# A change to a kernel

A Trainium2 kernel in Tile for eight cores. Each change is traced through the code before it is run; then its result is given, and at the end why.

## The inputs

From the reference program:

~~~python
kernel_name = 'mk_flamingo_gated_d1_seqx_r4_6d0349'
~~~

The reference program's inputs, by name, type and shape, before any split over the cores:

~~~text
x: bfloat16 [4, 512, 256]
ctx_1024: bfloat16 [4, 1024, 256]
g_xattn: bfloat16 [1]
g_ffn: bfloat16 [1]
L0_xattn_Wq: bfloat16 [256, 256]
L0_xattn_bq: bfloat16 [256]
L0_xattn_Wk: bfloat16 [256, 256]
L0_xattn_bk: bfloat16 [256]
L0_xattn_Wv: bfloat16 [256, 256]
L0_xattn_bv: bfloat16 [256]
L0_xattn_Wo: bfloat16 [256, 256]
L0_xattn_bo: bfloat16 [256]
L0_ffn_gate_w: bfloat16 [256, 8]
L0_ffn_gate_b: bfloat16 [8]
L0_ffn_sw1: bfloat16 [1, 256, 512]
L0_ffn_sb1: bfloat16 [1, 512]
L0_ffn_sw2: bfloat16 [1, 256, 256]
L0_ffn_sb2: bfloat16 [1, 256]
L0_ffn_rw1: bfloat16 [8, 256, 512]
L0_ffn_rb1: bfloat16 [8, 512]
L0_ffn_rw2: bfloat16 [8, 256, 256]
L0_ffn_rb2: bfloat16 [8, 256]
~~~

## The kernel

This version passes the check below.

~~~python
import numpy as np
import concourse.bass as bass
from concourse import mybir
from concourse.libnrt import (
    PhysicalAddress,
    get_dma_mask_from_physical,
    logical_to_physical_core_id,
)
BF = mybir.dt.bfloat16
FP = mybir.dt.float32
FR = mybir.dt.float32r
HF = mybir.dt.float16
AF = mybir.ActivationFunctionType
ALU = mybir.AluOpType
P = 128
NE = 9
def input_shard_spec():
    return {
        "x": (("core_a", "core_b"), "hbm", None),
        "ctx_1024": (("core_a", "core_b"), None, None),
    }
def kernel(tc, ins, outs):
    nc = tc.nc
    out = outs[0].rearrange("b s d -> (b s) d")
    with (
        tc.tile_pool(name="const", bufs=1) as cp,
        tc.tile_pool(name="work", bufs=2) as wp,
        tc.tile_pool(name="ptp", bufs=3) as ptp,
        tc.tile_pool(name="ps_s", bufs=2, space=bass.MemoryType.PSUM) as ps_s,
        tc.tile_pool(name="ps_o", bufs=1, space=bass.MemoryType.PSUM) as ps_o,
        tc.tile_pool(name="ps_w", bufs=3, space=bass.MemoryType.PSUM) as ps_w,
    ):
        with tc.manual_schedule():
            body(tc, nc, ins, out, cp, wp, ptp, ps_s, ps_o, ps_w)
def body(tc, nc, ins, out, cp, wp, ptp, ps_s, ps_o, ps_w):
    def bank(shape, dt=FP):
        return ps_w.tile(shape, dt, tag="w", name="w")
    def const(shape, dt, name):
        return cp.tile(shape, dt, name=name)
    row = lambda n: ins[n].rearrange("(a b) -> a b", a=1)
    half = lambda n: ins[n].rearrange("(c p) d -> p c d", p=P)
    x_sb = const([P, 2, 256], BF, "x_sb")
    ctx = const([P, 8, 256], BF, "ctx")
    wn = {n: const([P, 2, 256], BF, "wn_" + n) for n in ("Wk", "Wq", "Wv", "Wo")}
    xs = ins["x"][0].rearrange("(h p) d -> p h d", p=P)
    cs = ins["ctx_1024"][0].rearrange("(k p) d -> p k d", p=P)
    nc.sync.dma_start(out=x_sb[:, 0, :], in_=xs[:, 0, :])
    nc.scalar.dma_start(out=wn["Wk"][:], in_=half("L0_xattn_Wk"))
    nc.sync.dma_start(out=ctx[:, 0:2, :], in_=cs[:, 0:2, :])
    nc.scalar.dma_start(out=wn["Wq"][:], in_=half("L0_xattn_Wq"))
    nc.sync.dma_start(out=ctx[:, 2:4, :], in_=cs[:, 2:4, :])
    nc.sync.dma_start(out=ctx[:, 4:8, :], in_=cs[:, 4:8, :])
    nc.sync.dma_start(out=wn["Wv"][:], in_=half("L0_xattn_Wv"))
    nc.sync.dma_start(out=x_sb[:, 1, :], in_=xs[:, 1, :])
    nc.sync.dma_start(out=wn["Wo"][:], in_=half("L0_xattn_Wo"))
    nc.scalar.preload_act_table(AF.Exp)
    ident32 = const([P, P], FP, "ident32")
    ident = const([P, P], BF, "ident")
    identh = const([P, P], HF, "identh")
    hm = const([P, 8], FP, "hm")
    nc.gpsimd.memset(ident32[:], 1.0)
    nc.gpsimd.affine_select(out=ident32[:], in_=ident32[:], compare_op=ALU.is_equal, fill=0.0, base=0, pattern=[[-1, P]], channel_multiplier=1)
    brow = const([P, 3, 256], BF, "brow")
    nc.vector.memset(brow[:], 0.0)
    nc.gpsimd.dma_start(out=brow[0:1, 0, :], in_=row("L0_xattn_bq"))
    nc.gpsimd.dma_start(out=brow[0:1, 1, :], in_=row("L0_xattn_bv"))
    nc.gpsimd.memset(hm[:], 1.0)
    nc.gpsimd.affine_select(out=hm[:], in_=hm[:], compare_op=ALU.is_ge, fill=0.0, base=0, pattern=[[-16, 8]], channel_multiplier=1)
    nc.gpsimd.affine_select(out=hm[:], in_=hm[:], compare_op=ALU.is_ge, fill=0.0, base=15, pattern=[[16, 8]], channel_multiplier=-1)
    mhalf = const([P, 2], FP, "mhalf")
    nc.vector.memset(mhalf[:], -0.5)
    ebase = const([P, 8], FP, "ebase")
    nc.vector.memset(ebase[:], float(np.e))
    nc.vector.tensor_copy(ident[:], ident32[:])
    nc.vector.tensor_copy(identh[:], ident32[:])
    V = const([P, 8, 16, 17], BF, "V")
    nc.vector.memset(V[:, :, :, 16:17], 1.0)
    b1_pad = const([P, 512], BF, "b1_pad")
    b2_pad = const([P, 256], BF, "b2_pad")
    nc.vector.memset(b1_pad[:], 0.0)
    nc.vector.memset(b2_pad[:], 0.0)
    one0 = lambda n: ident[:, 0:1].to_broadcast([P, n])
    gts = const([P, 2], BF, "gts")
    gateb = const([P, 8], BF, "gateb")
    gatew = const([P, 2, 8], BF, "gatew")
    w1 = const([P, 2, NE, 512], BF, "w1")
    w2 = const([P, 2, NE, 256], BF, "w2")
    nc.sync.dma_start(out=brow[0:1, 2, :], in_=row("L0_xattn_bo"))
    nc.sync.dma_start(out=gts[:, 0:1], in_=row("g_xattn").to_broadcast([P, 1]))
    nc.sync.dma_start(out=gts[:, 1:2], in_=row("g_ffn").to_broadcast([P, 1]))
    nc.sync.dma_start(out=gateb[:], in_=row("L0_ffn_gate_b").to_broadcast([P, 8]))
    nc.sync.dma_start(out=gatew[:], in_=ins["L0_ffn_gate_w"].rearrange("(c p) e -> p c e", p=P))
    nc.sync.dma_start(out=b1_pad[0:8, :], in_=ins["L0_ffn_rb1"][:, :])
    nc.sync.dma_start(out=b1_pad[8:9, :], in_=ins["L0_ffn_sb1"][:, :])
    nc.sync.dma_start(out=b2_pad[0:8, :], in_=ins["L0_ffn_rb2"][:, :])
    nc.sync.dma_start(out=b2_pad[8:9, :], in_=ins["L0_ffn_sb2"][:, :])
    for c in range(2):
        nc.sync.dma_start(out=w1[:, c, 8, :], in_=ins["L0_ffn_sw1"][0][c * P:(c + 1) * P, :])
    for c in range(2):
        nc.sync.dma_start(out=w1[:, c, 0:8, :], in_=ins["L0_ffn_rw1"][:, c * P:(c + 1) * P, :].rearrange("e p f -> p e f"))
    for c in range(2):
        nc.sync.dma_start(out=w2[:, c, 8, :], in_=ins["L0_ffn_sw2"][0][c * P:(c + 1) * P, :])
        nc.sync.dma_start(out=w2[:, c, 0:8, :], in_=ins["L0_ffn_rw2"][:, c * P:(c + 1) * P, :].rearrange("e p f -> p e f"))
    def norm(src, dst):
        st = wp.tile([P, 6], FP, tag="st", name="st")
        mv = wp.tile([P, 2], FP, tag="mv", name="mv")
        ve = wp.tile([P, 1], FP, tag="ve", name="ve")
        rs = wp.tile([P, 1], FP, tag="rs", name="rs")
        nc.vector.bn_stats(st[:], src)
        nc.vector.bn_aggr(mv[:], st[:])
        nc.vector.tensor_scalar(ve[:], mv[:, 1:2], 1e-5, None, op0=ALU.add)
        nc.gpsimd.tensor_tensor(rs[:], ve[:], mhalf[:, 0:1], op=ALU.pow)
        nc.vector.tensor_scalar(dst, src, mv[:, 0:1], rs[:], op0=ALU.subtract, op1=ALU.mult)
    wT = {n: const([P, 2, 256], BF, "wT_" + n) for n in ("Wk", "Wq", "Wv")}
    woR = const([P, 2, 256], FR, "woR")
    ctxT = const([P, 2, 1024], BF, "ctxT")
    KT = const([P, 2, 1024], BF, "KT")
    QT = const([P, 2, 2, P], BF, "QT")
    QX = const([P, 2, 2, 8, P], BF, "QX")
    xn = const([P, 2, 256], HF, "xn")
    xnT = const([P, 2, 2, P], HF, "xnT")
    def t_weight(n, copy):
        pt = bank([P, 2, 256], BF)
        for o in range(2):
            for c in range(2):
                nc.tensor.transpose(pt[:, c, o * P:(o + 1) * P], wn[n][:, o, c * P:(c + 1) * P], ident[:])
        copy(wT[n][:] if n in wT else woR[:], pt[:])
    def t_ctx(k0, k1, copies):
        n = (k1 - k0) * P
        for c in range(2):
            pt = bank([P, n], BF)
            for k in range(k0, k1):
                nc.tensor.transpose(pt[:, (k - k0) * P:(k - k0 + 1) * P], ctx[:, k, c * P:(c + 1) * P], ident[:])
            copies[c](ctxT[:, c, k0 * P:k1 * P], pt[:])
    def t_x(h):
        norm(x_sb[:, h, :], xn[:, h, :])
    def t_x2(h):
        pt = bank([P, 2, P], HF)
        for c in range(2):
            nc.tensor.transpose(pt[:, c, :], xn[:, h, c * P:(c + 1) * P], identh[:])
        nc.vector.tensor_copy(xnT[:, h, :, :], pt[:])
    def proj_k(m, k0, k1, copy):
        n = (k1 - k0) * P
        pk = bank([P, n])
        for c in range(2):
            nc.tensor.matmul(pk[:], lhsT=wT["Wk"][:, c, m * P:(m + 1) * P], rhs=ctxT[:, c, k0 * P:k1 * P], start=c == 0, stop=c == 1)
        copy(KT[:, m, k0 * P:k1 * P], pk[:])
    def proj_q(m, hv):
        pq = bank([P, P])
        nc.tensor.matmul(pq[:], lhsT=brow[:, 0, m * P:(m + 1) * P], rhs=one0(P), start=True, stop=False)
        for c in range(2):
            nc.tensor.matmul(pq[:], lhsT=wT["Wq"][:, c, m * P:(m + 1) * P], rhs=xnT[:, hv, c, :], start=False, stop=c == 1)
        nc.vector.tensor_copy(QT[:, m, hv, :], pq[:])
    def expand_q(m, hv, hs, act=()):
        for h in hs:
            if h in act:
                nc.scalar.activation(QX[:, m, hv, h, :], QT[:, m, hv, :], AF.Copy, scale=hm[:, h:h + 1])
            else:
                nc.vector.tensor_scalar(QX[:, m, hv, h, :], QT[:, m, hv, :], hm[:, h:h + 1], None, op0=ALU.mult)
    def proj_v(k2, copy):
        pv = bank([P, 2, 256])
        for i in range(2):
            kt = 2 * k2 + i
            nc.tensor.matmul(pv[:, i, :], lhsT=one0(P), rhs=brow[:, 1, :], start=True, stop=False)
            for c in range(2):
                nc.tensor.matmul(pv[:, i, :], lhsT=ctxT[:, c, kt * P:(kt + 1) * P], rhs=wT["Wv"][:, c, :], start=False, stop=c == 1)
        copy(
            V[:, 2 * k2:2 * k2 + 2, :, 0:16].rearrange("p a h d -> p (a h) d"),
            pv[:].rearrange("p a (h d) -> p (a h) d", d=16))
    def order(g):
        hv, r = divmod(g, 16)
        m, r = divmod(r, 8)
        ktp, hq = divmod(r, 2)
        return hv, m, ktp, hq
    Sb, Pb, Ob = {}, {}, {}
    def score(g):
        hv, m, ktp, hq = order(g)
        S = Sb[g] = ps_s.tile([P, 2, 4, P], FP, tag="S", name="S")
        for i in range(2):
            kt = 2 * ktp + i
            nc.tensor.matmul(S[:, i, :, :], lhsT=KT[:, m, kt * P:(kt + 1) * P], rhs=QX[:, m, hv, 4 * hq:4 * hq + 4, :], start=True, stop=True)
    def expo(g):
        Pb[g] = ptp.tile([P, 2, 4, P], BF, tag="pt", name="pt")
        nc.scalar.activation(Pb[g][:], Sb.pop(g)[:], AF.Exp, scale=0.25)
    def pv(g):
        hv, m, ktp, hq = order(g)
        if g % 16 == 0:
            Ob[hv] = ps_o.tile([P, 16, 17], FP, tag="O", name="O")
        O, pt = Ob[hv], Pb.pop(g)
        for i in range(2):
            kt = 2 * ktp + i
            for h in range(4):
                head = m * 8 + hq * 4 + h
                first = g % 16 == 0 and i == 0 and h == 0
                nc.tensor.matmul(O[:, head, :], lhsT=pt[:, i, h, :], rhs=V[:, kt, head, :], start=first, stop=kt == 7, skip_group_check=True)
    tg = const([P, 2], FP, "tg")
    D = [dict() for _ in range(2)]
    dv_copy = nc.vector.tensor_copy
    ac_copy = nc.scalar.copy
    def out_a(hv):
        O = Ob[hv]
        rc = wp.tile([P, 16], FP, tag="rc", name="rc")
        nc.vector.reciprocal(rc[:], O[:, :, 16])
        at = D[hv]["at"] = wp.tile([P, 16, 16], FP, tag="at", name="at")
        nc.vector.tensor_tensor(at[:], O[:, :, 0:16], rc[:].unsqueeze(2).to_broadcast([P, 16, 16]), op=ALU.mult)
    def out_b(hv):
        pa = bank([P, 2, P])
        for c in range(2):
            nc.tensor.transpose(pa[:, c, :], D[hv]["at"][:, 8 * c:8 * c + 8, :].rearrange("p h d -> p (h d)"), ident32[:])
        aT = D[hv]["aT"] = wp.tile([P, 2, P], FR, tag="aT", name="aT")
        (ac_copy if hv else dv_copy)(aT[:], pa[:])
    def out_c(hv):
        po = bank([P, 256])
        nc.tensor.matmul(po[:], lhsT=one0(P), rhs=brow[:, 2, :], start=True, stop=False)
        for c in range(2):
            nc.tensor.matmul(po[:], lhsT=D[hv]["aT"][:, c, :], rhs=woR[:, c, :], start=False, stop=c == 1)
        x1 = D[hv]["x1"] = wp.tile([P, 256], FP, tag="x1", name="x1")
        nc.vector.scalar_tensor_tensor(x1[:], po[:], tg[:, 0:1], x_sb[:, hv, :], op0=ALU.mult, op1=ALU.add)
        xn2 = D[hv]["xn2"] = wp.tile([P, 256], HF, tag="xn2", name="xn2")
        norm(x1[:], xn2[:])
    def out_d(hv):
        px = bank([P, 2, P], HF)
        for c in range(2):
            nc.tensor.transpose(px[:, c, :], D[hv]["xn2"][:, c * P:(c + 1) * P], identh[:])
        xT = D[hv]["xT"] = wp.tile([P, 2, P], HF, tag="xT", name="xT")
        (ac_copy if hv else dv_copy)(xT[:], px[:])
    def gate_a(hv):
        xT = D[hv]["xT"]
        pg = bank([P, 8])
        for c in range(2):
            nc.tensor.matmul(pg[:], lhsT=xT[:, c, :], rhs=gatew[:, c, :], start=c == 0, stop=c == 1)
        lg = wp.tile([P, 8], FP, tag="lg", name="lg")
        nc.vector.tensor_tensor(lg[:], pg[:], gateb[:], op=ALU.add)
        m8 = wp.tile([P, 8], FP, tag="m8", name="m8")
        nc.vector.max(m8[:], lg[:])
        ld = wp.tile([P, 8], FP, tag="ld", name="ld")
        nc.vector.tensor_scalar(ld[:], lg[:], m8[:, 0:1], None, op0=ALU.subtract)
        ex = wp.tile([P, 8], FP, tag="ex", name="ex")
        nc.gpsimd.tensor_tensor(ex[:], ebase[:], ld[:], op=ALU.pow)
        mk = wp.tile([P, 8], FP, tag="mk", name="mk")
        nc.vector.tensor_scalar(mk[:], lg[:], m8[:, 1:2], None, op0=ALU.is_ge)
        D[hv].update(ex=ex, mk=mk)
    def gate_b(hv):
        ex, mk = D[hv]["ex"], D[hv]["mk"]
        sm = wp.tile([P, 1], FP, tag="sm", name="sm")
        nc.vector.tensor_reduce(sm[:], ex[:], axis=mybir.AxisListType.X, op=ALU.add)
        rm = wp.tile([P, 1], FP, tag="rm", name="rm")
        nc.vector.reciprocal(rm[:], sm[:])
        cw = cws[hv]
        nc.vector.scalar_tensor_tensor(cw[:, 0:8], ex[:], rm[:], mk[:], op0=ALU.mult, op1=ALU.mult)
        cwB = D[hv]["cwB"] = wp.tile([P, 8, P], BF, tag="cwB", name="cwB")
        for q in range(2):
            pb = bank([P, 4, P])
            for e in range(4):
                nc.tensor.matmul(pb[:, e, :], lhsT=cw[:, 4 * q + e:4 * q + e + 1].to_broadcast([P, P]), rhs=ident[:], start=True, stop=True)
            (ac_copy if hv else dv_copy)(cwB[:, 4 * q:4 * q + 4, :], pb[:])
        pw = bank([NE, P], BF)
        nc.tensor.transpose(pw[:], cw[:], ident[:])
        nc.vector.tensor_copy(cwT[hv][0:NE, :], pw[:])
    cws = [const([P, NE], BF, "cw%d" % i) for i in range(2)]
    cwT = [const([P, P], BF, "cwT%d" % i) for i in range(2)]
    H = [const([P, NE, 2, P], BF, "H%d" % i) for i in range(2)]
    yo = [const([P, 256], BF, "yo%d" % i) for i in range(2)]
    def bias1(ab, e):
        for f in range(4):
            nc.tensor.matmul(ab[:, f, :], lhsT=b1_pad[:, f * P:(f + 1) * P], rhs=ident[:, e:e + 1].to_broadcast([P, P]), start=f == 0, stop=False, skip_group_check=True)
    def up(ab, e, hv):
        for f in range(4):
            for c in range(2):
                nc.tensor.matmul(ab[:, f, :], lhsT=w1[:, c, e, f * P:(f + 1) * P], rhs=D[hv]["xT"][:, c, :], start=False, stop=c == 1, skip_group_check=True)
    def act(ab, es, hv, silu):
        n = len(es)
        sg = wp.tile([P, n, 2, P], BF, tag="sg%d" % n, name="sg")
        if silu:
            nc.scalar.activation(sg[:], ab[:, :, 0:2, :], AF.Silu)
        else:
            th = wp.tile([P, n, 2, P], BF, tag="th%d" % n, name="th")
            nc.scalar.activation(th[:], ab[:, :, 0:2, :], AF.Tanh, scale=0.5)
            nc.gpsimd.tensor_scalar(sg[:], th[:], 0.5, 0.5, op0=ALU.mult, op1=ALU.add)
        for i, e in enumerate(es):
            if e < 8:
                cb = D[hv]["cwB"][:, e:e + 1, :].to_broadcast([P, 2, P])
                nc.vector.tensor_tensor(sg[:, i], sg[:, i], cb, op=ALU.mult)
        if not silu:
            ss = wp.tile([P, n, 2, P], BF, tag="ss%d" % n, name="ss")
            nc.vector.tensor_tensor(ss[:], ab[:, :, 0:2, :], sg[:], op=ALU.mult)
            sg = ss
        e0 = es[0]
        nc.vector.tensor_tensor(H[hv][:, e0:e0 + n], ab[:, :, 2:4, :], sg[:], op=ALU.mult)
    def expert(e, hv, silu):
        ab = bank([P, 1, 4, P])
        bias1(ab[:, 0], e)
        up(ab[:, 0], e, hv)
        act(ab, [e], hv, silu)
    def down(hv, es, y, last):
        for e in es:
            for f in range(2):
                nc.tensor.matmul(y[:], lhsT=H[hv][:, e, f, :], rhs=w2[:, f, e, :], start=False, stop=last and e == es[-1] and f == 1)
    def down_start(hv):
        y = D[hv]["y"] = bank([P, 256])
        nc.tensor.matmul(y[:], lhsT=cwT[hv][:], rhs=b2_pad[:], start=True, stop=False)
        return y
    def finish(hv):
        nc.vector.scalar_tensor_tensor(yo[hv][:], D[hv]["y"][:], tg[:, 1:2], D[hv]["x1"][:], op0=ALU.mult, op1=ALU.add)
    t_weight("Wk", ac_copy)
    t_x(0)
    t_ctx(0, 2, (ac_copy, dv_copy))
    t_weight("Wq", ac_copy)
    proj_k(0, 0, 2, ac_copy)
    t_x2(0)
    proj_q(0, 0)
    expand_q(0, 0, range(4), act=(2, 3))
    score(0)
    t_ctx(2, 4, (dv_copy, dv_copy))
    t_weight("Wv", dv_copy)
    expand_q(0, 0, range(4, 8))
    score(1)
    proj_k(0, 2, 4, dv_copy)
    proj_v(0, dv_copy)
    recv = const([P, 2, 8, 256], BF, "recv")
    fill = {g: [] for g in range(32)}
    add = lambda g, f, *a, **k: fill[g].append(lambda: f(*a, **k))
    add(0, t_ctx, 4, 8, (dv_copy, dv_copy))
    add(1, proj_k, 0, 4, 8, dv_copy)
    add(1, proj_v, 1, dv_copy)
    add(2, proj_k, 1, 0, 4, dv_copy)
    add(3, proj_q, 1, 0)
    add(3, expand_q, 1, 0, range(4))
    add(3, proj_v, 2, dv_copy)
    add(4, expand_q, 1, 0, range(4, 8))
    add(5, proj_v, 3, dv_copy)
    add(6, proj_k, 1, 4, 8, dv_copy)
    add(7, t_x, 1)
    add(8, t_x2, 1)
    add(9, proj_q, 0, 1)
    add(9, expand_q, 0, 1, range(4))
    add(10, expand_q, 0, 1, range(4, 8))
    add(11, proj_q, 1, 1)
    add(11, expand_q, 1, 1, range(4))
    add(12, expand_q, 1, 1, range(4, 8))
    add(12, lambda: nc.scalar.activation(tg[:], gts[:], AF.Tanh))
    add(13, t_weight, "Wo", dv_copy)
    def late_consts():
        nc.gpsimd.memset(recv[:], 0.0)
        for hv in range(2):
            nc.gpsimd.memset(cwT[hv][:], 0.0)
            nc.gpsimd.memset(cws[hv][:, 8:9], 1.0)
            D[hv]["cw"] = None
    add(8, late_consts)
    add(15, out_a, 0)
    add(16, out_b, 0)
    add(17, out_c, 0)
    add(19, out_d, 0)
    add(20, gate_a, 0)
    add(21, expert, 8, 0, False)
    add(22, gate_b, 0)
    for g, e in ((24, 0), (26, 1), (28, 2), (30, 3)):
        add(g, expert, e, 0, False)
    for g in range(32):
        expo(g)
        if g + 2 < 32:
            score(g + 2)
        pv(g)
        for f in fill[g]:
            f()
    nc.scalar.preload_act_table(AF.Silu)
    out_a(1)
    expert(4, 0, True)
    out_b(1)
    expert(5, 0, True)
    out_c(1)
    expert(6, 0, True)
    expert(7, 0, True)
    pair = {}
    for k, es in enumerate(((0, 1), (2, 3))):
        pair[k] = ps_s.tile([P, 2, 4, P], FP, tag="S", name="ab2")
        for i, e in enumerate(es):
            bias1(pair[k][:, i], e)
    out_d(1)
    gate_a(1)
    y0 = down_start(0)
    ab8 = bank([P, 1, 4, P])
    bias1(ab8[:, 0], 8)
    up(ab8[:, 0], 8, 1)
    act(ab8, [8], 1, True)
    up(pair[0][:, 0], 0, 1)
    up(pair[0][:, 1], 1, 1)
    gate_b(1)
    act(pair[0], [0, 1], 1, True)
    up(pair[1][:, 0], 2, 1)
    up(pair[1][:, 1], 3, 1)
    act(pair[1], [2, 3], 1, True)
    down(0, [8, 0, 1, 2, 3, 4, 5, 6, 7], y0, True)
    finish(0)
    for k, es in ((2, (4, 5)), (3, (6, 7))):
        pair[k] = ps_s.tile([P, 2, 4, P], FP, tag="S", name="ab2")
        for i, e in enumerate(es):
            bias1(pair[k][:, i], e)
            up(pair[k][:, i], e, 1)
        act(pair[k], list(es), 1, True)
    y1 = down_start(1)
    down(1, [8, 0, 1, 2, 3, 4, 5, 6, 7], y1, True)
    finish(1)
    groups = [list(range(8))]
    with tc.collective(replica_groups=groups, shared_outs=[recv[:]], sems=2) as cc:
        for arm in tc.SwitchCoreId([mybir.EngineType.Pool]):
            rank = arm.logical % 8
            base = arm.logical - rank
            root = logical_to_physical_core_id(base, arm.node_id_4)
            pa = PhysicalAddress.from_phys(root, node_id=arm.node_id_4)
            if not rank:
                cc.wait_entry_barrier(synchronizes=[recv[:]])
            for hv in range(2):
                if rank:
                    cc.remote_dma(
                        recv[:, hv, rank, :], yo[hv][:],
                        remote_sem=cc.sems[hv], pid=pa.pnc, routing_id=pa.rid,
                        dma_engine_mask=get_dma_mask_from_physical(int(arm) % 128, root))
                else:
                    total = sum(
                        bin(get_dma_mask_from_physical(logical_to_physical_core_id(base + r, arm.node_id_4), root)).count("1")
                        for r in range(1, 8))
                    cc.wait_inc(cc.sems[hv], total, acquire=[recv[:]])
    ov = out.rearrange("(r h p) d -> h p r d", r=8, h=2)
    for hv in range(2):
        nc.sync.dma_start(out=ov[hv][:, 0, :], in_=yo[hv][:])
        nc.sync.dma_start(out=ov[hv][:, 1:8, :], in_=recv[:, hv, 1:8, :])
~~~

## The check

Each version is built for the chip and then run in the instruction-level simulator with its race detector on. The run must end, and the outputs must be finite and agree with the reference within bounds. A version can fail by a data race, a semaphore race, a deadlock, NaN or inf, wrong values, a read of memory that it has not written, or a refusal by the build. The simulator fills memory that was never written with NaN and refuses most reads of bytes that still belong to an earlier tile. Tile gives a tile its slot at its first write; tiles of one tag take their slots in the order in which the code first writes them, while other ready work may be reordered; a deadlock over slots is found when the kernel is built.

## Change 1, to the kernel above

~~~diff
--- before.py
+++ after.py
@@ -60,6 +60,8 @@
     hm = const([P, 8], FP, "hm")
     nc.gpsimd.memset(ident32[:], 1.0)
     nc.gpsimd.affine_select(out=ident32[:], in_=ident32[:], compare_op=ALU.is_equal, fill=0.0, base=0, pattern=[[-1, P]], channel_multiplier=1)
+    idle = const([P, 512], BF, "idle")
+    nc.vector.memset(idle[:], 0.0)
     brow = const([P, 3, 256], BF, "brow")
     nc.vector.memset(brow[:], 0.0)
     nc.gpsimd.dma_start(out=brow[0:1, 0, :], in_=row("L0_xattn_bq"))
@@ -67,8 +69,6 @@
     nc.gpsimd.memset(hm[:], 1.0)
     nc.gpsimd.affine_select(out=hm[:], in_=hm[:], compare_op=ALU.is_ge, fill=0.0, base=0, pattern=[[-16, 8]], channel_multiplier=1)
     nc.gpsimd.affine_select(out=hm[:], in_=hm[:], compare_op=ALU.is_ge, fill=0.0, base=15, pattern=[[16, 8]], channel_multiplier=-1)
-    mhalf = const([P, 2], FP, "mhalf")
-    nc.vector.memset(mhalf[:], -0.5)
     ebase = const([P, 8], FP, "ebase")
     nc.vector.memset(ebase[:], float(np.e))
     nc.vector.tensor_copy(ident[:], ident32[:])
@@ -104,34 +104,31 @@
     def norm(src, dst):
         st = wp.tile([P, 6], FP, tag="st", name="st")
         mv = wp.tile([P, 2], FP, tag="mv", name="mv")
-        ve = wp.tile([P, 1], FP, tag="ve", name="ve")
         rs = wp.tile([P, 1], FP, tag="rs", name="rs")
         nc.vector.bn_stats(st[:], src)
         nc.vector.bn_aggr(mv[:], st[:])
-        nc.vector.tensor_scalar(ve[:], mv[:, 1:2], 1e-5, None, op0=ALU.add)
-        nc.gpsimd.tensor_tensor(rs[:], ve[:], mhalf[:, 0:1], op=ALU.pow)
+        nc.gpsimd.tensor_scalar(rs[:], mv[:, 1:2], 1e-5, -0.5, op0=ALU.add, op1=ALU.pow)
         nc.vector.tensor_scalar(dst, src, mv[:, 0:1], rs[:], op0=ALU.subtract, op1=ALU.mult)
     wT = {n: const([P, 2, 256], BF, "wT_" + n) for n in ("Wk", "Wq", "Wv")}
     woR = const([P, 2, 256], FR, "woR")
     ctxT = const([P, 2, 1024], BF, "ctxT")
     KT = const([P, 2, 1024], BF, "KT")
-    QT = const([P, 2, 2, P], BF, "QT")
     QX = const([P, 2, 2, 8, P], BF, "QX")
     xn = const([P, 2, 256], HF, "xn")
     xnT = const([P, 2, 2, P], HF, "xnT")
-    def t_weight(n, copy):
-        pt = bank([P, 2, 256], BF)
+    def t_weight(n, copy, pt=None):
+        pt = bank([P, 2, 256], BF) if pt is None else pt
         for o in range(2):
             for c in range(2):
                 nc.tensor.transpose(pt[:, c, o * P:(o + 1) * P], wn[n][:, o, c * P:(c + 1) * P], ident[:])
         copy(wT[n][:] if n in wT else woR[:], pt[:])
-    def t_ctx(k0, k1, copies):
+    def t_ctx(k0, k1, copy, pt=None):
         n = (k1 - k0) * P
-        for c in range(2):
-            pt = bank([P, n], BF)
+        pt = bank([P, 2, n], BF) if pt is None else pt
+        for c in range(2):
             for k in range(k0, k1):
-                nc.tensor.transpose(pt[:, (k - k0) * P:(k - k0 + 1) * P], ctx[:, k, c * P:(c + 1) * P], ident[:])
-            copies[c](ctxT[:, c, k0 * P:k1 * P], pt[:])
+                nc.tensor.transpose(pt[:, c, (k - k0) * P:(k - k0 + 1) * P], ctx[:, k, c * P:(c + 1) * P], ident[:])
+        copy(ctxT[:, :, k0 * P:k1 * P], pt[:])
     def t_x(h):
         norm(x_sb[:, h, :], xn[:, h, :])
     def t_x2(h):
@@ -145,25 +142,24 @@
         for c in range(2):
             nc.tensor.matmul(pk[:], lhsT=wT["Wk"][:, c, m * P:(m + 1) * P], rhs=ctxT[:, c, k0 * P:k1 * P], start=c == 0, stop=c == 1)
         copy(KT[:, m, k0 * P:k1 * P], pk[:])
+    Qp = {}
     def proj_q(m, hv):
-        pq = bank([P, P])
+        pq = Qp[m, hv] = bank([P, P])
         nc.tensor.matmul(pq[:], lhsT=brow[:, 0, m * P:(m + 1) * P], rhs=one0(P), start=True, stop=False)
         for c in range(2):
             nc.tensor.matmul(pq[:], lhsT=wT["Wq"][:, c, m * P:(m + 1) * P], rhs=xnT[:, hv, c, :], start=False, stop=c == 1)
-        nc.vector.tensor_copy(QT[:, m, hv, :], pq[:])
     def expand_q(m, hv, hs, act=()):
         for h in hs:
             if h in act:
-                nc.scalar.activation(QX[:, m, hv, h, :], QT[:, m, hv, :], AF.Copy, scale=hm[:, h:h + 1])
+                nc.scalar.activation(QX[:, m, hv, h, :], Qp[m, hv][:], AF.Copy, scale=hm[:, h:h + 1])
             else:
-                nc.vector.tensor_scalar(QX[:, m, hv, h, :], QT[:, m, hv, :], hm[:, h:h + 1], None, op0=ALU.mult)
+                nc.vector.tensor_scalar(QX[:, m, hv, h, :], Qp[m, hv][:], hm[:, h:h + 1], None, op0=ALU.mult)
     def proj_v(k2, copy):
         pv = bank([P, 2, 256])
         for i in range(2):
             kt = 2 * k2 + i
-            nc.tensor.matmul(pv[:, i, :], lhsT=one0(P), rhs=brow[:, 1, :], start=True, stop=False)
             for c in range(2):
-                nc.tensor.matmul(pv[:, i, :], lhsT=ctxT[:, c, kt * P:(kt + 1) * P], rhs=wT["Wv"][:, c, :], start=False, stop=c == 1)
+                nc.tensor.matmul(pv[:, i, :], lhsT=ctxT[:, c, kt * P:(kt + 1) * P], rhs=wT["Wv"][:, c, :], start=c == 0, stop=c == 1)
         copy(
             V[:, 2 * k2:2 * k2 + 2, :, 0:16].rearrange("p a h d -> p (a h) d"),
             pv[:].rearrange("p a (h d) -> p (a h) d", d=16))
@@ -197,6 +193,19 @@
     D = [dict() for _ in range(2)]
     dv_copy = nc.vector.tensor_copy
     ac_copy = nc.scalar.copy
+    b1c = const([P, 4, NE], FP, "b1c")
+    hb1 = const([P, 2, NE], FP, "hb1")
+    bvB = const([P, 2, P], FR, "bvB")
+    def bias_cols():
+        pb = bank([P, 4, NE])
+        for f in range(4):
+            nc.tensor.matmul(pb[:, f, :], lhsT=b1_pad[:, f * P:(f + 1) * P], rhs=ident[:, 0:NE], start=True, stop=True)
+        nc.vector.tensor_copy(b1c[:], pb[:])
+        nc.vector.tensor_scalar(hb1[:], pb[:, 0:2, :], 0.5, None, op0=ALU.mult)
+        pv_ = bank([P, 2, P])
+        for c in range(2):
+            nc.tensor.matmul(pv_[:, c, :], lhsT=brow[:, 1, c * P:(c + 1) * P], rhs=one0(P), start=True, stop=True)
+        nc.vector.tensor_copy(bvB[:], pv_[:])
     def out_a(hv):
         O = Ob[hv]
         rc = wp.tile([P, 16], FP, tag="rc", name="rc")
@@ -212,6 +221,8 @@
     def out_c(hv):
         po = bank([P, 256])
         nc.tensor.matmul(po[:], lhsT=one0(P), rhs=brow[:, 2, :], start=True, stop=False)
+        for c in range(2):
+            nc.tensor.matmul(po[:], lhsT=bvB[:, c, :], rhs=woR[:, c, :], start=False, stop=False)
         for c in range(2):
             nc.tensor.matmul(po[:], lhsT=D[hv]["aT"][:, c, :], rhs=woR[:, c, :], start=False, stop=c == 1)
         x1 = D[hv]["x1"] = wp.tile([P, 256], FP, tag="x1", name="x1")
@@ -264,34 +275,44 @@
     def bias1(ab, e):
         for f in range(4):
             nc.tensor.matmul(ab[:, f, :], lhsT=b1_pad[:, f * P:(f + 1) * P], rhs=ident[:, e:e + 1].to_broadcast([P, P]), start=f == 0, stop=False, skip_group_check=True)
-    def up(ab, e, hv):
+    def up(ab, e, hv, first=False):
         for f in range(4):
             for c in range(2):
-                nc.tensor.matmul(ab[:, f, :], lhsT=w1[:, c, e, f * P:(f + 1) * P], rhs=D[hv]["xT"][:, c, :], start=False, stop=c == 1, skip_group_check=True)
-    def act(ab, es, hv, silu):
+                nc.tensor.matmul(ab[:, f, :], lhsT=w1[:, c, e, f * P:(f + 1) * P], rhs=D[hv]["xT"][:, c, :], start=first and c == 0, stop=c == 1, skip_group_check=not first)
+    def act(ab, es, hv):
         n = len(es)
         sg = wp.tile([P, n, 2, P], BF, tag="sg%d" % n, name="sg")
-        if silu:
-            nc.scalar.activation(sg[:], ab[:, :, 0:2, :], AF.Silu)
-        else:
-            th = wp.tile([P, n, 2, P], BF, tag="th%d" % n, name="th")
-            nc.scalar.activation(th[:], ab[:, :, 0:2, :], AF.Tanh, scale=0.5)
-            nc.gpsimd.tensor_scalar(sg[:], th[:], 0.5, 0.5, op0=ALU.mult, op1=ALU.add)
+        nc.scalar.activation(sg[:], ab[:, :, 0:2, :], AF.Silu)
         for i, e in enumerate(es):
             if e < 8:
                 cb = D[hv]["cwB"][:, e:e + 1, :].to_broadcast([P, 2, P])
                 nc.vector.tensor_tensor(sg[:, i], sg[:, i], cb, op=ALU.mult)
-        if not silu:
-            ss = wp.tile([P, n, 2, P], BF, tag="ss%d" % n, name="ss")
-            nc.vector.tensor_tensor(ss[:], ab[:, :, 0:2, :], sg[:], op=ALU.mult)
-            sg = ss
         e0 = es[0]
         nc.vector.tensor_tensor(H[hv][:, e0:e0 + n], ab[:, :, 2:4, :], sg[:], op=ALU.mult)
-    def expert(e, hv, silu):
+    def expert(e, hv):
         ab = bank([P, 1, 4, P])
         bias1(ab[:, 0], e)
         up(ab[:, 0], e, hv)
-        act(ab, [e], hv, silu)
+        act(ab, [e], hv)
+    AB = {}
+    def expert_pe(e, hv):
+        AB[e] = bank([P, 4, P])
+        up(AB[e], e, hv, first=True)
+    def expert_act(e, hv):
+        ab = AB.pop(e)
+        th = wp.tile([P, 2, P], BF, tag="th", name="th")
+        for f in range(2):
+            nc.scalar.activation(th[:, f, :], ab[:, f, :], AF.Tanh, bias=hb1[:, f, e:e + 1], scale=0.5)
+        sg = wp.tile([P, 2, P], BF, tag="sg", name="sg")
+        nc.gpsimd.tensor_scalar(sg[:], th[:], 0.5, 0.5, op0=ALU.mult, op1=ALU.add)
+        if e < 8:
+            cb = D[hv]["cwB"][:, e:e + 1, :].to_broadcast([P, 2, P])
+            nc.vector.tensor_tensor(sg[:], sg[:], cb, op=ALU.mult)
+        ss = wp.tile([P, 2, P], BF, tag="ss", name="ss")
+        for f in range(2):
+            nc.vector.scalar_tensor_tensor(ss[:, f, :], ab[:, f, :], b1c[:, f, e:e + 1], sg[:, f, :], op0=ALU.add, op1=ALU.mult)
+        for f in range(2):
+            nc.vector.scalar_tensor_tensor(H[hv][:, e, f, :], ab[:, 2 + f, :], b1c[:, 2 + f, e:e + 1], ss[:, f, :], op0=ALU.add, op1=ALU.mult)
     def down(hv, es, y, last):
         for e in es:
             for f in range(2):
@@ -302,60 +323,64 @@
         return y
     def finish(hv):
         nc.vector.scalar_tensor_tensor(yo[hv][:], D[hv]["y"][:], tg[:, 1:2], D[hv]["x1"][:], op0=ALU.mult, op1=ALU.add)
-    t_weight("Wk", ac_copy)
-    t_x(0)
-    t_ctx(0, 2, (ac_copy, dv_copy))
-    t_weight("Wq", ac_copy)
+    warm = bank([P, 512])
+    for _ in range(6):
+        nc.tensor.matmul(warm[:], lhsT=idle[:, 0:P], rhs=idle[:], start=True, stop=True)
+    pa = ps_s.tile([P, 2, 2, 512], BF, tag="S", name="pa")
+    pb = ps_s.tile([P, 2, 2, 512], BF, tag="S", name="pb")
+    sub = lambda t, i: t[:, i].rearrange("p a n -> p (a n)")[:, 0:512].rearrange("p (c n) -> p c n", c=2)
+    t_weight("Wk", ac_copy, sub(pa, 0))
+    norm(x_sb[:, 0, :], xn[:, 0, :])
+    t_ctx(0, 2, dv_copy, sub(pb, 0))
+    t_weight("Wq", ac_copy, sub(pa, 1))
+    t_x2(0)
     proj_k(0, 0, 2, ac_copy)
-    t_x2(0)
     proj_q(0, 0)
     expand_q(0, 0, range(4), act=(2, 3))
+    t_ctx(2, 4, dv_copy)
+    t_weight("Wv", dv_copy, sub(pb, 1))
     score(0)
-    t_ctx(2, 4, (dv_copy, dv_copy))
-    t_weight("Wv", dv_copy)
     expand_q(0, 0, range(4, 8))
+    proj_k(0, 2, 4, dv_copy)
     score(1)
-    proj_k(0, 2, 4, dv_copy)
     proj_v(0, dv_copy)
     recv = const([P, 2, 8, 256], BF, "recv")
     fill = {g: [] for g in range(32)}
     add = lambda g, f, *a, **k: fill[g].append(lambda: f(*a, **k))
-    add(0, t_ctx, 4, 8, (dv_copy, dv_copy))
+    add(0, t_ctx, 4, 8, dv_copy)
     add(1, proj_k, 0, 4, 8, dv_copy)
     add(1, proj_v, 1, dv_copy)
+    add(2, proj_q, 1, 0)
     add(2, proj_k, 1, 0, 4, dv_copy)
-    add(3, proj_q, 1, 0)
     add(3, expand_q, 1, 0, range(4))
     add(3, proj_v, 2, dv_copy)
     add(4, expand_q, 1, 0, range(4, 8))
     add(5, proj_v, 3, dv_copy)
     add(6, proj_k, 1, 4, 8, dv_copy)
-    add(7, t_x, 1)
+    add(7, norm, x_sb[:, 1, :], xn[:, 1, :])
     add(8, t_x2, 1)
     add(9, proj_q, 0, 1)
-    add(9, expand_q, 0, 1, range(4))
-    add(10, expand_q, 0, 1, range(4, 8))
+    add(9, expand_q, 0, 1, range(8))
     add(11, proj_q, 1, 1)
-    add(11, expand_q, 1, 1, range(4))
-    add(12, expand_q, 1, 1, range(4, 8))
+    add(11, expand_q, 1, 1, range(8))
     add(12, lambda: nc.scalar.activation(tg[:], gts[:], AF.Tanh))
     add(13, t_weight, "Wo", dv_copy)
+    add(14, bias_cols)
     def late_consts():
         nc.gpsimd.memset(recv[:], 0.0)
         for hv in range(2):
             nc.gpsimd.memset(cwT[hv][:], 0.0)
             nc.gpsimd.memset(cws[hv][:, 8:9], 1.0)
-            D[hv]["cw"] = None
     add(8, late_consts)
     add(15, out_a, 0)
     add(16, out_b, 0)
     add(17, out_c, 0)
     add(19, out_d, 0)
     add(20, gate_a, 0)
-    add(21, expert, 8, 0, False)
-    add(22, gate_b, 0)
-    for g, e in ((24, 0), (26, 1), (28, 2), (30, 3)):
-        add(g, expert, e, 0, False)
+    add(23, gate_b, 0)
+    for g, e in ((21, 8), (24, 0), (26, 1), (28, 2), (30, 3)):
+        add(g, expert_pe, e, 0)
+        add(g + 1, expert_act, e, 0)
     for g in range(32):
         expo(g)
         if g + 2 < 32:
@@ -365,12 +390,11 @@
             f()
     nc.scalar.preload_act_table(AF.Silu)
     out_a(1)
-    expert(4, 0, True)
+    expert(4, 0)
     out_b(1)
-    expert(5, 0, True)
     out_c(1)
-    expert(6, 0, True)
-    expert(7, 0, True)
+    expert(5, 0)
+    expert(6, 0)
     pair = {}
     for k, es in enumerate(((0, 1), (2, 3))):
         pair[k] = ps_s.tile([P, 2, 4, P], FP, tag="S", name="ab2")
@@ -378,26 +402,27 @@
             bias1(pair[k][:, i], e)
     out_d(1)
     gate_a(1)
-    y0 = down_start(0)
     ab8 = bank([P, 1, 4, P])
     bias1(ab8[:, 0], 8)
     up(ab8[:, 0], 8, 1)
-    act(ab8, [8], 1, True)
+    act(ab8, [8], 1)
     up(pair[0][:, 0], 0, 1)
     up(pair[0][:, 1], 1, 1)
     gate_b(1)
-    act(pair[0], [0, 1], 1, True)
+    act(pair[0], [0, 1], 1)
     up(pair[1][:, 0], 2, 1)
     up(pair[1][:, 1], 3, 1)
-    act(pair[1], [2, 3], 1, True)
-    down(0, [8, 0, 1, 2, 3, 4, 5, 6, 7], y0, True)
-    finish(0)
+    act(pair[1], [2, 3], 1)
+    expert(7, 0)
     for k, es in ((2, (4, 5)), (3, (6, 7))):
         pair[k] = ps_s.tile([P, 2, 4, P], FP, tag="S", name="ab2")
         for i, e in enumerate(es):
             bias1(pair[k][:, i], e)
             up(pair[k][:, i], e, 1)
-        act(pair[k], list(es), 1, True)
+        act(pair[k], list(es), 1)
+    y0 = down_start(0)
+    down(0, [8, 0, 1, 2, 3, 4, 5, 6, 7], y0, True)
+    finish(0)
     y1 = down_start(1)
     down(1, [8, 0, 1, 2, 3, 4, 5, 6, 7], y1, True)
     finish(1)
~~~

### Trace

1. Hunks in order.
   - New const `idle` [P,512] BF, memset on Vector. `mhalf` is removed.
   - `norm`: `ve` is dropped and `rs` comes from one `nc.gpsimd.tensor_scalar` on `mv[:, 1:2]`.
   - `QT` is removed. `t_weight` and `t_ctx` accept a supplied `pt`, and `t_ctx` uses one [P,2,n] tile and one copy.
   - `proj_q` keeps its bank in `Qp`; `expand_q` reads PSUM directly. `proj_v` loses its bias matmul.
   - New consts `b1c`, `hb1`, `bvB`, and `bias_cols`. `out_c` gains two matmuls.
   - `up` gains `first`; `act` keeps only Silu; new `expert_pe` and `expert_act` use tags `th`, `sg`, `ss`.
   - Prologue: `warm` in tag `w`, `pa` and `pb` in tag `S`, new order. The fill table is reworked.
   - Tail: `expert(7, 0)`, `down_start(0)`, `down(0…)` and `finish(0)` move later.

2. PSUM space. `pa` is [P,2,2,512] BF: 2·2·512·2 = 4096 B, equal to S at 2·4·128·4 = 4096 B. `ps_s` takes 4 banks, `ps_o` 1 (16·17·4 = 1088 B), `ps_w` 3, so 8 in all. `t_ctx(4, 8)` asks for [P,2,512] BF = 2048 B, exactly one bank. `warm` is 512 FP = 2048 B.

3. `sub(t, i)`: `t[:, i]` holds 1024 BF elements, one 2048 B bank. The first 512 become [P,2,256], the shape `t_weight` writes and the shape `t_ctx(0, 2)` writes with n = 256. Wk uses bank 0 of `pa`, Wq bank 1; ctx 0–1 uses bank 0 of `pb`, Wv bank 1. Every copied element is written by one of four transposes, each 128 columns wide. While ScalarE reads bank 0 of `pa`, the PE writes bank 1, a different bank.

4. Tag `S` order: `pa` is first written by the Wk transposes, `pb` by ctx, then `score(0)` needs the slot of `pa`. Is a reader of `pa` issued after `score(0)`? The Wq copy is its last reader and precedes it. `score(1)` takes the slot of `pb`, whose last reader is the Wv copy, written before `score(0)`. No cycle.

5. Tag `w`, 3 slots, now with a long-lived `Qp`. Prologue: 1 `warm`, 2 `t_x2`, 3 `proj_k`, 4 `proj_q(0,0)`, 5 `t_ctx(2,4)`, then `expand_q(0,0,4..7)` reads tile 4, then 6 `proj_k`, 7 `proj_v`. Tile 7 needs one of tiles 4, 5 and 6 released, and the last reader of each comes earlier in the code. `warm` has no reader and is finished after six matmuls.

6. Middle: fill[2] opens `proj_q(1,0)` as b and `proj_k` as b+1; fill[3] expands heads 0–3 and opens `proj_v(2)` as b+2; fill[4] expands heads 4–7; fill[5] opens b+3, which needs one of these three released. The last reader of b is in fill[4], one fill earlier. This point closes. At g = 9 and 11, `expand_q(…, range(8))` follows its `proj_q` directly.

7. Can ScalarE (heads 2, 3) and VectorE (0, 1) read the `Qp` bank together? The Trainium skill's PSUM page states that even read against read by two engines on one bank and quadrant raises `PSUM_COLLISION`. Tile's bank tracking serializes any same-bank pair of two engines within a tensor, and both reads go through `Qp[m, hv][:]`, one tile. `expert_act` also reads `ab` on both engines; there `ss` additionally waits on `sg`, made from both `th` halves.

8. Producers before readers in the loop.
   - `score(2)` at g = 0 needs KT 256–511: `proj_k(0, 2, 4)` precedes `score(1)`. `score(4)` at g = 2 needs 512–767: fill[1].
   - `score(8)` at g = 6 needs QX m = 1: fill[3]; `score(9)` at g = 7 needs heads 4–7: fill[4]. Its KT comes from fill[2].
   - `score(12)` at g = 10: KT from fill[6]. `score(16)` at g = 14: fill[9]. `score(24)` at g = 22: fill[11].
   - V for `pv(2)`, `pv(4)`, `pv(6)`: fills 1, 3, 5.

9. Value bias moved. `bvB[p,c,m]` = sum over k of `brow[k,1,cP+p]`·`one0` = bv[cP+p], since `one0` is 1 only on row 0. Softmax weights sum to one after `out_a` divides by column 16, so adding bv afterwards is the same. `out_c` adds bvB·woR over both c, giving bv through Wo, and the group has `start` on the first matmul and `stop` on the last. `bias_cols` (fill 14) and woR (fill 13) precede fill[17]. The FR tile is produced by `tensor_copy`, as `aT` is for hv = 0.

10. `bias_cols`: `pb[m,f,n]` = b1_pad[n, fP+m] for n = 0..8, with rows 0–8 filled by DMA over a memset tile. Each f is a complete start/stop matmul on disjoint columns. A later `first_mm` clears bits, not data, so earlier columns survive.

11. `up(first=True)`: f = 0, c = 0 starts; c = 1 adds; f = 1, c = 0 clears the bank's bits after f = 0 has closed; f = 3 likewise. No interleaved group stays open, so sums stand. With `first` false, `start` is False and the bias matmul still starts the bank.

12. `expert_act` arithmetic: tanh(0.5·h + 0.5·b1) uses `hb1` = 0.5·b1; sg = 0.5·th + 0.5 = sigmoid(h + b1). `ss` = (h + b1)·sg·cw for f = 0, 1; H = (up + b1)·ss using columns 2+f. Same formula as before. Each scalar is a [P,1] FP column; `scalar_tensor_tensor` has one PSUM tensor input and one SBUF input.

13. Is `cwB` ready? `gate_b(0)` is fill[23], the first expert below 8 acts in fill[25]; expert 8 skips it. The `AB` banks: 21→22, 24→25, 26→27, 28→29, 30→31, with no foreign bank between each pair, and `gate_b` opens its three after `AB[8]` is consumed.

14. `norm` on GpSimd: input `mv` and output `rs` are SBUF, add then pow with immediates (var + 1e-5)^-0.5. GpSimd already ran pow through `tensor_tensor` and a two-op `tensor_scalar`. The Trainium skill does not list which ALU pairs that engine takes; nothing printed refuses it.

15. Removed names: `mhalf`, `QT`, `t_x`, `D[hv]["cw"]` have no remaining reader. `idle` is memset before `warm`. The outer `pa`, `pb` are shadowed by locals in `out_b`, `gate_b`, `bias_cols`; the later `pa = PhysicalAddress…` follows all uses.

16. Tail: pairs 2 and 3 need pairs 0 and 1, whose `act` precedes them. `y0` is opened after `expert(7, 0)`, so H[0] is complete, and `finish(0)` precedes the collective. `x1` and `cwB` have two allocations for two slots. The collective's semaphores are untouched.

17. No fault is left standing. The riskiest access is the long-held `Qp` bank, read by two engines in the prologue: steps 5 and 6 close the slots, and Tile's same-tensor bank ordering closes the reads. Residual doubt lies with the GpSimd add/pow pair. The forecast is a pass.

Verdict before the run: it passes the check (chance of passing: 82 in 100).

### Result

The version was refused by the build.

~~~text
AssertionError: tensor_scalar on nc.gpsimd: op0=add and op1=pow must each be one of bypass, add, subtract, mult, max, min, is_equal, is_gt, is_ge, is_le, is_lt, the Pool engine's TENSOR_SCALAR op set (neuron-cc: NCC_IXCG966 "Instruction engine check failed (Pool)"; a bit-vector op pair is a Vector-engine-only form there, NCC_IBIR766). not_equal and the bit-vector ops run on nc.vector.tensor_scalar; divide, pow, mod and abs_max on neither engine's tensor_scalar
~~~

## Trying a fix

The message refuses a `tensor_scalar` on `nc.gpsimd` with `op0=add` and `op1=pow`: its list for Pool holds add but not pow, and it says that pow runs on neither engine's `tensor_scalar`. Change 1 wrote that pair into `norm`, in the line that fills `rs`; step 14 left it open and step 17 forecast a pass. The `nc.gpsimd.tensor_scalar` in `expert_act` uses mult and add, both listed, so it can stay. Moving the line to Vector would not help. The repair has to supply (var + 1e-5)^-0.5 with a legal add and a legal pow: Vector's add into `ve`, then Pool's `tensor_tensor` pow with a tile of -0.5, the form of the passing kernel that `gate_a` also uses. This needs `ve` and `mhalf`, which the change removed.

~~~diff
--- before.py
+++ after.py
@@ -70,4 +70,6 @@
     nc.gpsimd.affine_select(out=hm[:], in_=hm[:], compare_op=ALU.is_ge, fill=0.0, base=0, pattern=[[-16, 8]], channel_multiplier=1)
     nc.gpsimd.affine_select(out=hm[:], in_=hm[:], compare_op=ALU.is_ge, fill=0.0, base=15, pattern=[[16, 8]], channel_multiplier=-1)
+    mhalf = const([P, 2], FP, "mhalf")
+    nc.vector.memset(mhalf[:], -0.5)
     ebase = const([P, 8], FP, "ebase")
     nc.vector.memset(ebase[:], float(np.e))
@@ -108,5 +110,7 @@
         nc.vector.bn_stats(st[:], src)
         nc.vector.bn_aggr(mv[:], st[:])
-        nc.gpsimd.tensor_scalar(rs[:], mv[:, 1:2], 1e-5, -0.5, op0=ALU.add, op1=ALU.pow)
+        ve = wp.tile([P, 1], FP, tag="ve", name="ve")
+        nc.vector.tensor_scalar(ve[:], mv[:, 1:2], 1e-5, None, op0=ALU.add)
+        nc.gpsimd.tensor_tensor(rs[:], ve[:], mhalf[:, 0:1], op=ALU.pow)
         nc.vector.tensor_scalar(dst, src, mv[:, 0:1], rs[:], op0=ALU.subtract, op1=ALU.mult)
     wT = {n: const([P, 2, 256], BF, "wT_" + n) for n in ("Wk", "Wq", "Wv")}
~~~

Both operations return to forms that the passing kernel built, and `mhalf` is filled before any `norm`. The space added is small: `mhalf`, 8 B of data per partition, and two small slots of `ve`, each read before the next but one is written. The risk lies in what the refusal hid, since the build stopped at the first `norm`: the `Qp` banks, the `sub` views of `pa` and `pb`, and `up` with `first=True`. Recounted, they close, so a pass is likely. Chance of passing: 87 in 100.

The patched version passed the check.

The patched version passed, so the simulator found no second fault behind the refusal; it was not run on a chip. The patch cures the fault for the check. It gives up one part of the change, the folding of the add and the power into one instruction, and keeps the rest. The "form" shared with `gate_a` is only the `tensor_tensor` pow: `gate_a` raises `ebase` to `ld`, with no tile of -0.5.

## Why change 1 failed

The rule comes from the build's message: each op of a `tensor_scalar` on `nc.gpsimd` is tested against that instruction's own set. The first call that meets the test is `norm(x_sb[:, 0, :], xn[:, 0, :])` in the prologue. Before the change `norm` kept clear of it, since its add was a Vector `tensor_scalar` and its power a `tensor_tensor` with `mhalf[:, 0:1]` as the exponent.

On a chip. The build refuses this version, so no program exists and nothing reaches a chip.

The trace in hindsight. Step 14 looked at the right line and closed with "nothing printed refuses it", taking the absence of a rule as permission. Its support was that GpSimd "already ran pow through `tensor_tensor` and a two-op `tensor_scalar`", but these are different instructions. In the kernel before the change, the one `tensor_scalar` on that engine used `op0=ALU.mult, op1=ALU.add`, and every `pow` was a `tensor_tensor`. The old `norm` hinted at the limit: it spent a constant tile and an extra Vector add to reach `pow` that way. That is a hint and not proof; the exact list had to be known.

Step 17's "No fault is left standing" was false. It did name the add/pow pair as the residual doubt, yet ranked the `Qp` bank as the riskiest access. Step 15 lists `t_x` among the removed names, but the change drops only its calls; `def t_x(h):` stays in the code without a caller, which is harmless. The slots and banks of steps 4 to 6 and 13 close, and the patched version passed with those lines unchanged.

To carry over. When a change folds two instructions into one `tensor_scalar` on GpSimd, check each ALU op against that instruction's own op set on that engine; a `pow` accepted in `tensor_tensor` shows nothing about `tensor_scalar`.
